# A change to a kernel

A Trainium2 kernel in raw Bass. Each change is traced through the code before it is run; then its result is given, and at the end why.

## The inputs

The reference program's inputs, by name, type and shape:

~~~text
x: float32 [16, 128, 256]
ctx_2048: float32 [16, 128, 256]
L0_attn_w_qkv: float32 [6144, 256]
L0_attn_w_o: float32 [256, 2048]
L0_xattn_Wq: float32 [128, 128]
L0_xattn_bq: float32 [128]
L0_xattn_Wk: float32 [128, 128]
L0_xattn_bk: float32 [128]
L0_xattn_Wv: float32 [128, 128]
L0_xattn_bv: float32 [128]
L0_xattn_Wo: float32 [128, 128]
L0_xattn_bo: float32 [128]
L0_ffn_gate_w: float32 [8, 256]
L0_ffn_shared_gate_w: float32 [1, 256]
L0_ffn_shared_gate_up_w: float32 [1408, 256]
L0_ffn_shared_down_w: float32 [256, 704]
L0_ffn_w13: float32 [8, 352, 256]
L0_ffn_w2: float32 [8, 256, 176]
L1_attn_Ws: float32 [256, 32]
L1_attn_Wa: float32 [256, 32]
L1_attn_Wo: float32 [256, 256]
L1_attn_bo: float32 [256]
L1_xattn_w: float32 [256]
L1_xattn_u: float32 [256]
L1_ffn_norm_w: float32 [256]
L1_ffn_gate_w: float32 [16, 256]
L1_ffn_gate_b: float32 [16]
L1_ffn_w1: float32 [16, 512, 256]
L1_ffn_b1: float32 [16, 512]
L1_ffn_w2: float32 [16, 256, 256]
L1_ffn_b2: float32 [16, 256]
~~~

## The kernel

This version passes the check below. Parts that the changes do not touch are left out, as marked.

~~~python
from contextlib import ExitStack
import concourse.bass as bass
import numpy as np
from concourse import mybir
F32 = mybir.dt.float32
BF16 = mybir.dt.bfloat16
ALU = mybir.AluOpType
ACT = mybir.ActivationFunctionType
AX = mybir.AxisListType
P = 128
B = 16
D = 256
KC = D // P
H = 16
HD = 128
G = 4
HG = H // G
# ... lines 18 to 21 left out
def reached(eng, sem, count):
    if not isinstance(count, int) or count > 0:
        eng.wait_ge(sem, count)
class Room:
# ... lines 26 to 28 left out
    def sb(self, name, shape, dt=F32):
        return self.stack.enter_context(self.nc.sbuf_tensor(f"{self.prefix}_{name}", shape, dt))
    def ps(self, shape):
        bank = self.banks.pop(0)[:]
        return bank if len(shape) == 2 else bank.rearrange("p (a b) -> p a b", a=shape[1])
    def sem(self, name):
        self.taken.append(self.nc.alloc_semaphore(name=f"{self.prefix}_{name}"))
        return self.taken[-1]
    def sems(self, names):
        return [self.sem(n) for n in names.split()]
# ... lines 39 to 43 left out
class RowNorm:
    def __init__(self, nc, room, X, eps):
        self.nc, self.X, self.eps, self.in_loop = nc, X, eps, True
# ... lines 47 to 52 left out
        self.row_ready, self.kept, self.bn_ready, self.moments_ready = room.sems(
            "row_ready row_kept bn_ready moments_ready")
        self.stats_ready, self.root_ready, self.rstd_ready, self.normed = room.sems(
            "stats_ready root_ready rstd_ready normed")
    def put(self, dve, b):
        nc = self.nc
        dve.wait_ge(self.row_ready, b + 1)
        nc.vector.tensor_scalar(self.X[:, bass.ds(b * D, D)], self.row[:], 0.0, None,
                                ALU.add).then_inc(self.kept, 1)
        nc.vector.bn_stats(self.moments[:], self.row[:]).then_inc(self.bn_ready, 1)
        dve.wait_ge(self.bn_ready, b + 1)
        nc.vector.tensor_scalar(self.all_moments[:, bass.ds(b, 1), :].rearrange("p b s -> p (b s)"),
                                self.moments[:], 0.0, None, ALU.add).then_inc(self.moments_ready, 1)
# ... lines 66 to 71 left out
    def scalar_part(self, act):
        act.wait_ge(self.stats_ready, B)
        self.nc.scalar.activation(self.root[:], self.stats[:, :, 1], ACT.Sqrt,
                                  bias=self.eps[:]).then_inc(self.root_ready, 1)
    def vector_part(self, dve):
# ... lines 77 to 80 left out
        dve.wait_ge(self.root_ready, 1)
        nc.vector.reciprocal(self.rstd[:], self.root[:]).then_inc(self.rstd_ready, 1)
        dve.wait_ge(self.rstd_ready, 1)
        if self.in_loop:
            dve.wait_ge(self.kept, B)
        for b in range(B):
# ... lines 87 to 93 stand in the diff
    sin = room.sb("sin", [P, HD])
    mask = room.sb("mask", [P, P])
    xin = room.sb("xin", [P, D])
    xT = room.sb("xT", [P, KC, P])
    t1 = room.sb("t1", [P, 2, GW])
    t2 = room.sb("t2", [P, 2, GW])
# ... lines 100 to 106 left out
    inverse = room.sb("inverse", [P, HG])
    pT = room.sb("pT", [P, HG, P])
    oT = room.sb("oT", [P, HG, P])
    norm = RowNorm(nc, room, X, eps)
# ... lines 111 to 115 left out
    o_ps = room.ps([P, HG, P])
    x_loaded, table_loaded, wo_loaded = room.sems("x_loaded table_loaded wo_loaded")
    w_loaded = [room.sem(f"w_loaded{g}") for g in range(G)]
    xin_ready, xT_done, xT_copied = room.sems("xin_ready xT_done xT_copied")
    made = room.sems("q_made k_made v_made")
# ... lines 121 to 124 left out
    s_made, s_taken, s_max, max_ready, e_ready = room.sems("s_made s_taken s_max max_ready e_ready")
    inv_ready, p_ready, pT_made, pT_copied = room.sems("inv_ready p_ready pT_made pT_copied")
    o_made, oT_copied, wo_done = room.sems("o_made oT_copied wo_done")
    SCALE = float(1.0 / np.sqrt(HD))
    U = B * G
    def sequences(eng, unit, tail):
        for g in range(G):
            unit(0, g)
        with eng.Fori(1, B - 1) as b:
# ... lines 134 to 137 left out
    def live(b, g, back=0):
        return not isinstance(b, int) or 0 <= b * G + g - back < B * G
    def has_next(b):
        return not isinstance(b, int) or b + 1 < B
    with nc.Block() as block:
        @block.sync
        def _(sp):
            sp.dma_start(X[:, 0:D], A["x"][:, 0, :]).then_inc(x_loaded, 16)
            for g in range(G):
                for c in range(KC):
                    sp.dma_start(wqkv[:, c, g], A["wqkv"][:, c, g]).then_inc(w_loaded[g], 16)
            sp.dma_start(wo[:], A["wo"]).then_inc(wo_loaded, 16)
        @block.gpsimd
        def _(pool):
            def unit(b, g):
                u = b * G + g
                for i in range(2):
                    pool.wait_ge(taken[i], u + 1)
                    reached(pool, turned[i], u)
                    nc.gpsimd.tensor_tensor(qk[:, i], t1[:, i], t2[:, i],
                                            ALU.add).then_inc(rotated[i], 1)
                if g == 0 and has_next(b):
                    pool.wait_ge(xT_done, b + 1)
                    nc.gpsimd.tensor_copy(xin[:], X[:, bass.ds((b + 1) * D, D)]).then_inc(xin_ready, 1)
# ... lines 162 to 164 left out
            sequences(pool, unit, 0)
        @block.scalar
        def _(act):
            act.dma_start(cos[:], A["cos"]).then_inc(table_loaded, 16)
            act.dma_start(sin[:], A["sin"]).then_inc(table_loaded, 16)
# ... lines 170 to 175 stand in the diff
            def unit(b, g):
                u = b * G + g
                if live(b, g, 1):
                    for i in range(2):
                        act.wait_ge(turned[i], u)
                        reached(act, s_made, u - 1)
                        nc.scalar.copy(qkT[:, i], turn_ps[:]).then_inc(copied[i], 1)
                if live(b, g, 2):
                    act.wait_ge(pT_made, u - 1)
                    reached(act, o_made, u - 2)
                    nc.scalar.copy(pT[:], pT_ps[:]).then_inc(pT_copied, 1)
                if live(b, g):
                    act.wait_ge(made[2], u + 1)
                    reached(act, o_made, u - 3)
                    nc.scalar.copy(v[:, g], qkv_ps[2][:]).then_inc(taken[2], 1)
                    if g == G - 1 and has_next(b):
                        copy_xT(b + 1)
                if live(b, g, 1):
                    act.wait_ge(max_ready, u)
# ... lines 195 to 199 left out
                if live(b, g, 2):
                    act.wait_ge(o_made, u - 1)
                    reached(act, wo_done, u - 2)
                    nc.scalar.copy(oT[:], o_ps[:]).then_inc(oT_copied, 1)
            copy_xT(0)
            sequences(act, unit, 2)
            norm.scalar_part(act)
        @block.tensor
        def _(pe):
            def turn(i, b, g):
                u = b * G + g
                pe.wait_ge(rotated[i], u)
                if i == 0:
                    reached(pe, copied[1], u - 1)
                    if g == 0 and has_next(b - 1 if isinstance(b, int) else b):
# ... lines 215 to 217 left out
                for h in range(HG):
                    m = nc.tensor.transpose(turn_ps[:, h * HD:(h + 1) * HD],
                                            qk[:, i, h * HD:(h + 1) * HD], ident[:])
# ... lines 221 to 249 left out
            def unit(b, g):
# ... lines 251 to 272 left out
                if live(b, g, 1):
# ... lines 274 to 278 left out
                    m.then_inc(s_made, 1)
                if live(b, g, 2):
                    pe.wait_ge(pT_copied, u - 1)
                    reached(pe, oT_copied, u - 2)
                    for h in range(HG):
                        m = nc.tensor.matmul(o_ps[:, h], v[:, (g - 2) % G, h * HD:(h + 1) * HD],
# ... lines 285 to 289 left out
        def _(dve):
            half = HD // 2
            def rotate(i, b, g):
                u = b * G + g
                src = qkv_ps[i][:].rearrange("p (h e) -> p h e", h=HG)
                a = t1[:, i].rearrange("p (h e) -> p h e", h=HG)
                c = t2[:, i].rearrange("p (h e) -> p h e", h=HG)
                dve.wait_ge(made[i], u + 1)
                reached(dve, rotated[i], u)
                nc.vector.tensor_tensor(a, src, cos[:, None, :].to_broadcast([P, HG, HD]), ALU.mult)
                nc.vector.tensor_tensor(c[:, :, 0:half], src[:, :, half:HD],
                                        sin[:, None, 0:half].to_broadcast([P, HG, half]), ALU.mult)
                nc.vector.tensor_tensor(c[:, :, half:HD], src[:, :, 0:half],
                                        sin[:, None, half:HD].to_broadcast([P, HG, half]),
                                        ALU.mult).then_inc(taken[i], 1)
            def unit(b, g):
                u = b * G + g
                if live(b, g, 2):
                    dve.wait_ge(e_ready, u - 1)
                    nc.vector.reciprocal(inverse[:], total[:]).then_inc(inv_ready, 1)
                    dve.wait_ge(inv_ready, u - 1)
                    nc.vector.tensor_tensor(p[:], p[:], inverse[:, :, None].to_broadcast([P, HG, P]),
                                            ALU.mult).then_inc(p_ready, 1)
# ... lines 313 to 315 left out
                if g == 2 and live(b, g, 6):
                    dve.wait_ge(wo_done, b * G)
                    nc.vector.tensor_tensor(norm.row[:], X[:, bass.ds((b - 1) * D, D)], y_ps[:, 0:D],
                                            ALU.add).then_inc(norm.row_ready, 1)
                    norm.put(dve, b - 1)
                if live(b, g, 1):
                    dve.wait_ge(s_made, u)
                    reached(dve, e_ready, u - 1)
                    nc.vector.scalar_tensor_tensor(s[:], s_ps[:], SCALE,
                                                   mask[:, None, :].to_broadcast([P, HG, P]),
                                                   ALU.mult, ALU.add).then_inc(s_taken, 1)
                    dve.wait_ge(s_taken, u)
                    nc.vector.tensor_reduce(negmax[:], s[:], AX.X, ALU.max, negate=True).then_inc(max_ready, 1)
# ... lines 329 to 335 stand in the diff
    NPAR = 2
# ... lines 337 to 352 stand in the diff
    V = [room.sb(f"V{j}", [P, KC, H, VW]) for j in range(R)]
    negmax = room.sb("negmax", [P, KC, H])
    high = room.sb("high", [P, KC, H], BF16)
    pair = room.sb("pair", [P, KC, NPAR, H])
    shift = room.sb("shift", [NPAR * H, D], BF16)
    pr = [room.sb(f"pr{j}", [P, KC, D]) for j in range(2)]
    oT = room.sb("oT", [P, 4, D])
    inverse = room.sb("inverse", [P, KC, H])
    o = room.sb("o", [P, KC, H, FD])
    onT = room.sb("onT", [P, D])
    norm = RowNorm(nc, room, X, eps)
    a_ps = room.ps([P, KC, D])
    b_ps = room.ps([P, KC, D])
# ... lines 366 to 373 stand in the diff
    high_ready, pair_ready, pair_turned, shift_ready = room.sems("high_ready pair_ready pair_turned shift_ready")
    s_made, p_ready, pv_done = room.sems("s_made p_ready pv_done")
# ... lines 376 to 400 stand in the diff
                for n, m, k in RUNS:
                    rows = slice(n * FD, (n + m) * FD)
                    sp.dma_start(KS[j][rows].rearrange("r h s -> r (h s)"), src[0:m, 1]).then_inc(stacked, 16)
# ... lines 404 to 441 stand in the diff
            def take_qk(b):
                act.wait_ge(qk_made, b + 1)
                reached(act, part2, b)
                nc.scalar.activation(full[:, 0], a_ps[:, 0], ACT.Identity, bias=bq[:], scale=SCALE)
                nc.scalar.activation(full[:, 1], a_ps[:, 1], ACT.Identity,
                                     bias=bias[:, 1:2]).then_inc(qk_taken, 1)
                act.wait_ge(qk_taken, b + 1)
                reached(act, parts_out, b * 16)
                nc.scalar.copy(part[:, 0], full[:]).then_inc(part0, 1)
            def second_part(b):
# ... lines 452 to 485 stand in the diff
            take_qk(0)
            second_part(0)
            rounds(act, work)
# ... lines 489 to 605 stand in the diff
                    nc.vector.tensor_copy(high[:], negmax[:]).then_inc(high_ready, 1)
                    dve.wait_ge(high_ready, r + 1)
# ... lines 608 to 618 stand in the diff
def ffn(nc, room, A, X, ident, eps):
    E, W, SW = 8, 176, 704
    GROUPS = [(e * W, W, e) for e in range(E)] + [(E * W + at, min(256, SW - at), E) for at in range(0, SW, 256)]
    NG = len(GROUPS)
    LAST = [max(p for p in range(-NG, k) if p % NG % 3 == k % 3) + 1 for k in range(NG)]
# ... lines 624 to 629 left out
    R = 2
# ... lines 631 to 642 left out
    inverse = room.sb("inverse", [P, 1])
# ... lines 644 to 649 left out
    norm = RowNorm(nc, room, X, eps)
# ... lines 651 to 655 left out
    w_loaded, down_loaded, ready = room.sems("w_loaded down_loaded ready")
    up_loaded = [room.sem(f"up_loaded{k}") for k in range(NG)]
# ... lines 658 to 660 left out
    r_made, r_taken, r_max, e_ready, r_inv, p_ready = room.sems("r_made r_taken r_max e_ready r_inv p_ready")
# ... lines 662 to 670 left out
    def exists(b):
        return not isinstance(b, int) or 0 <= b < B
    with nc.Block() as block:
# ... lines 674 to 682 left out
        def _(pool):
            def copy(b):
                reached(pool, x_turned, b)
                nc.gpsimd.tensor_copy(xin[:], X[:, bass.ds(b * D, D)]).then_inc(xin_ready, 1)
            def work(r, j):
                if exists(r + 1):
                    copy(r + 1)
# ... lines 690 to 700 left out
            def work(r, j):
                for k in range(NG):
                    n = GROUPS[k][1]
                    if exists(r):
                        act.wait_ge(up_made, r * NG + k + 1)
                        reached(act, gate_ready, r * NG + LAST[k])
                        nc.scalar.activation(th[k % 3][:, 0:n], up_ps[k % 3][:, 0:n],
                                             ACT.Tanh, scale=0.5).then_inc(th_ready, 1)
                    if k < NB and exists(r - 1):
                        act.wait_ge(hT_made, (r - 1) * NB + k + 1)
                        reached(act, down_done, (r - 1) * NB + k - 1)
                        m = 4 if k < NB - 1 else 1
                        nc.scalar.copy(hT[k % 2][:, 0:m], hT_ps[k % 2][:, 0:m]).then_inc(hT_copied, 1)
                    if k == 7 and exists(r + 1):
                        copy_xT(r + 1, 1 - j)
                if exists(r + 1):
                    router_exp(r + 1)
# ... lines 718 to 826 left out
def low_rank_attention(nc, room, A, X, ident, eps):
    RANK = 32
    SCALE = float(1.0 / np.sqrt(np.float32(RANK)))
    R = 4
# ... lines 831 to 841 left out
    inverse = room.sb("inverse", [P, 1])
    pT = [room.sb(f"pT{j}", [P, P]) for j in range(2)]
    oT = [room.sb(f"oT{j}", [P, KC, P]) for j in range(2)]
    xb = [room.sb(f"xb{j}", [P, D]) for j in range(2)]
    norm = RowNorm(nc, room, X, eps)
# ... lines 847 to 850 left out
    o_ps = room.ps([P, 512])
    y_ps = room.ps([P, 512])
    w_loaded, = room.sems("w_loaded")
    xin_ready, x_turned, xT_copied, sa_made, sa_copied = room.sems(
        "xin_ready x_turned xT_copied sa_made sa_copied")
    s_made, s_taken, max_ready, e_ready, inv_ready, p_ready = room.sems(
        "s_made s_taken max_ready e_ready inv_ready p_ready")
    pT_made, pT_copied, o_made, oT_copied, y_made, xb_ready = room.sems(
# ... lines 859 to 868 left out
    def exists(b):
        return not isinstance(b, int) or 0 <= b < B
# ... lines 871 to 880 left out
            def work(r, j):
                if exists(r):
                    reached(pool, o_made, r - R + 1)
                    nc.gpsimd.tensor_copy(xin[j][:], X[:, bass.ds(r * D, D)]).then_inc(xin_ready, 1)
                if exists(r - 5):
                    reached(pool, norm.row_ready, r - 6)
                    nc.gpsimd.tensor_tensor(xb[(j - 5) % 2][:], X[:, bass.ds((r - 5) * D, D)], bo[:],
                                            ALU.add).then_inc(xb_ready, 1)
# ... lines 889 to 984 left out
def wkv(nc, room, A, X, ident, eps):
# ... lines 986 to 1012 left out
    norm = RowNorm(nc, room, X, eps)
# ... lines 1014 to 1016 left out
    w_loaded, cleared, ready = room.sems("w_loaded cleared ready")
    v_loaded = room.sems("v_loaded0 v_loaded1")
    xin_ready, turned, kv_copied = room.sems("xin_ready turned kv_copied")
    o_ready, no_ready, arg_dve, arg_pool, ex_ready = room.sems("o_ready no_ready arg_dve arg_pool ex_ready")
    ev_ready, p_ready, q_ready, enter_ready, old_ready = room.sems("ev_ready p_ready q_ready enter_ready old_ready")
    num_ready, den1_ready, den_ready, inv_ready, y_ready = room.sems("num_ready den1_ready den_ready inv_ready y_ready")
# ... lines 1023 to 1031 left out
    def exists(u):
        return not isinstance(u, int) or 0 <= u < U
# ... lines 1034 to 1040 left out
            def work(r, c, g):
                if exists(r):
                    reached(sp, turned, r - 1)
                    sp.dma_start(vin[c][:], part(A["ctx"], g, c)).then_inc(v_loaded[c], 16)
# ... lines 1045 to 1082 left out
            def work(r, c, g):
                if exists(r):
                    act.wait_ge(turned, r + 1)
                    reached(act, den_ready, r - 1)
                    nc.scalar.copy(k[c][:, :, 1:], k_ps[c][:])
                    nc.scalar.copy(v[c][:], v_ps[c][:]).then_inc(kv_copied, 1)
                    act.wait_ge(arg_dve, r + 1)
                    act.wait_ge(arg_pool, r + 1)
                    reached(act, num_ready, r - 1)
                    nc.scalar.activation(ex[c][:, :, :, 1:].rearrange("p k b t -> p (k b) t"),
                                         arg[c][:].rearrange("p k b t -> p (k b) t"), ACT.Exp).then_inc(ex_ready, 1)
# ... lines 1094 to 1098 left out
            def work(r, c, g):
                if exists(r):
                    pe.wait_ge(xin_ready, r + 1)
                    pe.wait_ge(v_loaded[c], 16 * (g + 1))
                    reached(pe, kv_copied, r - 1)
                    for n in range(BG):
                        nc.tensor.transpose(k_ps[c][:, n], xin[c][:, n], ident[:])
                        m = nc.tensor.transpose(v_ps[c][:, n], vin[c][:, n], ident[:])
                    m.then_inc(turned, 1)
                if exists(r - 2):
                    pe.wait_ge(y_ready, r - 1)
                    reached(pe, added, r - 3)
                    for n in range(BG):
                        m = nc.tensor.transpose(y_ps[c][:, n], y[c][:, n], ident[:])
                    m.then_inc(y_turned, 1)
# ... lines 1114 to 1167 left out
def mixture(nc, room, A, X, ident, eps):
    E, I, TOP = 16, 256, 4
# ... lines 1170 to 1175 left out
    R = 2
# ... lines 1177 to 1198 left out
    inverse = room.sb("inverse", [P, 1])
# ... lines 1200 to 1207 left out
    norm = RowNorm(nc, room, X, eps)
    up_ps = [[room.ps([P, NT]) for h in range(2)] for ic in range(IC)]
    y_ps = [[room.ps([P, 2, D]) for h in range(2)] for j in range(2)]
    x_ps, l_ps, g_ps, b_ps = up_ps[0][0], up_ps[0][1], up_ps[1][0], up_ps[1][1]
    w_loaded, filled, squared, rms_ready, scale_ready = room.sems("w_loaded filled squared rms_ready scale_ready")
# ... lines 1213 to 1216 left out
    nm_ready, chosen_ready, e_ready, kept_ready, total_ready, inv_ready, g_ready, g_kept = room.sems(
# ... lines 1218 to 1230 left out
    def exists(b):
        return not isinstance(b, int) or 0 <= b < B
# ... lines 1233 to 1244 left out
    with nc.Block() as block:
        @block.sync
        def _(sp):
            def load(e, j):
                sp.dma_start(w1[j][:].rearrange("p c i h n -> p (c i h n)"),
                             A["m_w1"][bass.ds(e, 1)].rearrange("o p n -> (o p) n")).then_inc(w1_loaded[j], 16)
                sp.dma_start(w2[j][:].rearrange("p c n -> p (c n)"),
                             A["m_w2"][bass.ds(e, 1)].rearrange("o p n -> (o p) n")).then_inc(w2_loaded[j], 16)
# ... lines 1253 to 1266 left out
            def work(r, j):
                if exists(r - 1):
                    pool.wait_ge(t_copied, r)
                    for c in range(KC):
                        m = nc.gpsimd.tensor_copy(tT[:, bass.ds((r - 1) * P + c * B * P, P)], tT1[1 - j][:, c])
                    m.then_inc(t_kept, 1)
                if exists(r - 3):
                    pool.wait_ge(g_ready, r - 2)
                    nc.gpsimd.tensor_copy(gates[:, bass.ds((r - 3) * E, E)], gates1[1 - j][:]).then_inc(g_kept, 1)
# ... lines 1276 to 1286 left out
            def work(r, j):
                if exists(r - 1):
                    act.wait_ge(t_turned, r)
                    reached(act, t_kept, r - 2)
                    reached(act, l_made, r - 2)
                    for c in range(KC):
                        m = nc.scalar.mul(tT1[1 - j][:, c], x_ps[:, c * P:(c + 1) * P], norm_w[:, c:c + 1])
                    m.then_inc(t_copied, 1)
                if exists(r - 2):
                    act.wait_ge(chosen_ready, r - 1)
                    reached(act, kept_ready, r - 3)
                    nc.scalar.activation(expd[j][:], logits[j][:, 0:E], ACT.Exp, bias=negmax[j][:]).then_inc(e_ready, 1)
                if exists(r - 3):
                    act.wait_ge(g_turned, r - 2)
                    reached(act, b2_made, r - 4)
                    nc.scalar.copy(gT[1 - j][:], g_ps[0:E, 0:P]).then_inc(g_copied, 1)
# ... lines 1303 to 1320 left out
        def _(pe):
# ... lines 1322 to 1343 left out
            def unit(e, tt, j):
                u = e * TT + tt
                if live(e, tt):
                    if tt == 0:
                        half = e // R + 1 if isinstance(e, int) else None
# ... lines 1349 to 1470 left out
def by_feature(w, name):
    if name in "vo":
        return w
    return w.reshape(H, P // H, -1).transpose(1, 0, 2).reshape(w.shape)
def lay_out(t):
# ... lines 1476 to 1483 left out
    return {
        "x": c(t["x"].transpose(1, 0, 2)),
        "ident": np.eye(P, dtype=np.float32),
        "cos": cos, "sin": sin, "mask": band_mask(WINDOW),
        "wqkv": c(t["L0_attn_w_qkv"].reshape(3, G, GW, KC, P).transpose(4, 3, 1, 0, 2)),
        "ctx": c(t["ctx_2048"].transpose(1, 0, 2)).reshape(P, B * D),
# ... lines 1490 to 1506 left out
        "wo": c(t["L0_attn_w_o"].reshape(D, H, P).transpose(2, 1, 0)),
    }
def program(nc, A, out, stages="ABCDEF"):
    with ExitStack() as outer:
        banks = [outer.enter_context(nc.psum_tensor(f"bank{n}", [P, 512], F32)) for n in range(8)]
        room = Room(nc, outer, "all", banks)
# ... lines 1513 to 1519 stand in the diff
                sp.dma_start(ident[:], A["ident"]).then_inc(start, 16)
                sp.wait_ge(start, 16)
            @block.vector
            def _(dve):
                nc.vector.memset(eps[:], EPS).then_inc(made, 1)
                dve.wait_ge(made, 1)
        if stages[0] != "A":
            with nc.Block() as block:
                @block.sync
# ... lines 1529 to 1540 stand in the diff
            def _(sp):
                sp.dma_start(out.rearrange("b t d -> t b d"), X[:].rearrange("p (b d) -> p b d", b=B)).then_inc(stored, 16)
                sp.wait_ge(stored, 16)
def kernel(**inputs):
    import concourse.bacc as bacc
# ... lines 1546 to 1548 left out
    A = {n: nc.dram_tensor(f"in_{n}", a.shape, mybir.dt.from_np(a.dtype), kind="ExternalInput").ap()
         for n, a in arrays.items()}
    out = nc.dram_tensor("out", (B, P, D), F32, kind="ExternalOutput").ap()
    program(nc, A, out)
    r = run_bass_kernel_spmd(nc, [{f"in_{n}": a for n, a in arrays.items()}], core_ids=[0])
    return r.results[0]["out"]
~~~

## The check

Each version is built for the chip and then run in the instruction-level simulator with its race detector on. The run must end, and the outputs must be finite and agree with the reference within bounds. A version can fail by a data race, a semaphore race, a deadlock, NaN or inf, wrong values, a read of memory that it has not written, or a refusal by the build. The simulator fills memory that was never written with NaN and refuses most reads of bytes that still belong to an earlier tile.

## Change 1, to the kernel above

~~~diff
--- before.py
+++ after.py
@@ -87,7 +87,7 @@
             row = self.X[:, b * D:(b + 1) * D]
             nc.vector.tensor_scalar(row, row, self.stats[:, b, 0:1], self.rstd[:, b:b + 1],
                                     ALU.subtract, ALU.mult).then_inc(self.normed, 1)
-def self_attention(nc, room, A, X, ident, eps):
+def self_attention(nc, room, A, X, ident, eps, ctx, ctx_loaded):
     wqkv = room.sb("wqkv", [P, KC, G, 3, GW])
     wo = room.sb("wo", [P, H, D])
     cos = room.sb("cos", [P, HD])
@@ -170,6 +170,7 @@
             act.dma_start(mask[:], A["mask"]).then_inc(table_loaded, 16)
             act.dma_start(X[:, D:B * D].rearrange("p (b d) -> p b d", b=B - 1),
                           A["x"][:, 1:B, :]).then_inc(table_loaded, 16)
+            act.dma_start(ctx[:], A["ctx"]).then_inc(ctx_loaded, 16)
             def copy_xT(b):
                 act.wait_ge(xT_done, b + 1)
                 nc.scalar.copy(xT[:].rearrange("p c t -> p (c t)"), turn_ps[:, 0:D]).then_inc(xT_copied, 1)
@@ -329,7 +330,7 @@
             dve.wait_ge(table_loaded, 64)
             sequences(dve, unit, 3)
             norm.vector_part(dve)
-def cross_attention(nc, room, A, X, ident, eps):
+def cross_attention(nc, room, A, X, ident, eps, ctx, ctx_loaded):
     FD = 8
     RUNS = ((0, 3, 0), (3, 2, 1), (5, 1, 2))
     SHIFT = FD * 6
@@ -337,16 +338,15 @@
     VW = 32
     SCALE = float(1.0 / np.sqrt(P))
     N_STACK = 2 * len(RUNS)
-    NR = 1 + 3 * 3
-    R = 3
+    R = 4
     spread = nc.dram_tensor("spread", [R, 6, P, D], BF16, kind="Internal").ap()
     w = room.sb("w", [P, 4, P])
     bias = room.sb("bias", [P, 4])
     bq = room.sb("bq", [P, 1])
-    ctx = [room.sb(f"ctx{j}", [P, D]) for j in range(R)]
     full = room.sb("full", [P, 2, D])
     rest = room.sb("rest", [P, 2, D])
     part = room.sb("part", [P, 3, 2, D], BF16)
+    cin = [room.sb(f"cin{j}", [P, D]) for j in range(2)]
     QS = [room.sb(f"QS{j}", [P, H, D], BF16) for j in range(R)]
     KS = [room.sb(f"KS{j}", [P, H, D], BF16) for j in range(R)]
     zero = room.sb("zero", [NPAR, H * D], BF16)
@@ -366,8 +366,10 @@
     m_ps = [room.ps([P, KC, D]) for j in range(2)]
     s_ps = [room.ps([P, KC, D]) for j in range(2)]
     o_ps = [room.ps([P, KC, D]) for j in range(2)]
-    w_loaded, ready, ctx_loaded, parts_out, zeroed, stacked, shifted = room.sems(
-        "w_loaded ready ctx_loaded parts_out zeroed stacked shifted")
+    cin_ready = room.sem("cin_ready")
+    w_loaded, zero_ready, v_cleared, parts_out, zeroed, stacked, shifted = room.sems(
+        "w_loaded zero_ready v_cleared parts_out zeroed stacked shifted")
+    cleared = [room.sem(f"cleared{j}") for j in range(R)]
     qk_made, qk_taken, v_made, v_ready = room.sems("qk_made qk_taken v_made v_ready")
     bq_ready, part0, part1, part2, rest0 = room.sems("bq_ready part0 part1 part2 rest0")
     m_made, max_ready = room.sems("m_made max_ready")
@@ -376,25 +378,25 @@
     oT_copied, nat_made, inv_ready, o_ready = room.sems("oT_copied nat_made inv_ready o_ready")
     onT_made, onT_copied, y_made = room.sems("onT_made onT_copied y_made")
     def rounds(eng, work):
-        for r in range(R):
+        for r in range(R - 1):
             work(r, r)
-        with eng.Fori(R, B - R, R) as r:
-            for j in range(R):
-                work(r + j, j)
-        for r in range(B - 1, B + 2):
+        with eng.Fori(R - 1, B - R, R) as r:
+            for n in range(R):
+                work(r + n, (R - 1 + n) % R)
+        for r in range(B - 1, B + 3):
             work(r, r % R)
     def exists(b):
         return not isinstance(b, int) or 0 <= b < B
     with nc.Block() as block:
         @block.sync
         def _(sp):
-            def load(b, j):
-                sp.dma_start(ctx[j][:], A["ctx"][:, bass.ds(b * D, D)]).then_inc(ctx_loaded, 16)
             def stack(b, j):
                 sp.wait_ge(part2, b + 1)
                 sp.dma_start(spread[j].rearrange("n p s -> p n s"),
                              part[:].rearrange("p k i s -> p (k i) s")).then_inc(parts_out, 16)
-                reached(sp, s_made, (b - 2) * H)
+                reached(sp, s_made, (b - 3) * H)
+                if isinstance(b, int) and b < R:
+                    sp.wait_ge(cleared[b], 1)
                 sp.dma_start(QS[j][SHIFT:SHIFT + NPAR].rearrange("n h s -> n (h s)"), zero[:]).then_inc(zeroed, 16)
                 sp.wait_ge(parts_out, 16 * (b + 1))
                 src = spread[j].rearrange("(k i) (d h) s -> k i d (h s)", i=2, d=FD)
@@ -404,38 +406,37 @@
                     sp.dma_start(QS[j][rows].rearrange("r h s -> r (h s)"),
                                  src[k:k + 1, 0].to_broadcast([m, FD, H * D])).then_inc(stacked, 16)
             def work(r, j):
+                if exists(r - 1):
+                    sp.wait_ge(shift_ready, r)
+                    for n in range(NPAR):
+                        sp.dma_start(QS[(j - 1) % R][SHIFT + n:SHIFT + n + 1],
+                                     shift[n * H:(n + 1) * H]).then_inc(shifted, 16)
                 if exists(r + 1):
-                    reached(sp, v_made, r - 1)
-                    sp.wait_ge(w_loaded, 32)
-                    load(r + 1, (j + 1) % R)
                     stack(r + 1, (j + 1) % R)
-                if exists(r):
-                    sp.wait_ge(shift_ready, r + 1)
-                    for n in range(NPAR):
-                        sp.dma_start(QS[j][SHIFT + n:SHIFT + n + 1],
-                                     shift[n * H:(n + 1) * H]).then_inc(shifted, 16)
             sp.dma_start(w[:], A["xw"]).then_inc(w_loaded, 16)
             sp.dma_start(bias[:], A["xbias"]).then_inc(w_loaded, 16)
-            load(0, 0)
-            sp.wait_ge(ready, NR + 1)
+            sp.wait_ge(zero_ready, 1)
             stack(0, 0)
             rounds(sp, work)
         @block.gpsimd
         def _(pool):
-            nc.gpsimd.memset(zero[:], 0.0).then_inc(ready, 1)
-            for j in range(R):
-                nc.gpsimd.memset(V[j][:, :, :, FD:VW], 0.0).then_inc(ready, 1)
-                nc.gpsimd.memset(QS[j][:], 0.0).then_inc(ready, 1)
-                nc.gpsimd.memset(KS[j][:], 0.0).then_inc(ready, 1)
+            nc.gpsimd.memset(zero[:], 0.0).then_inc(zero_ready, 1)
             def split(b):
                 pool.wait_ge(part0, b + 1)
                 nc.gpsimd.tensor_tensor(rest[:], full[:], part[:, 0], ALU.subtract).then_inc(rest0, 1)
                 pool.wait_ge(part1, b + 1)
                 nc.gpsimd.tensor_tensor(part[:, 2], rest[:], part[:, 1], ALU.subtract).then_inc(part2, 1)
             def work(r, j):
+                if isinstance(r, int) and r < R:
+                    nc.gpsimd.memset(V[r][:, :, :, FD + 1:VW], 0.0)
+                    nc.gpsimd.memset(V[r][:, :, :, FD:FD + 1], 1.0).then_inc(v_cleared, 1)
+                if exists(r):
+                    reached(pool, v_made, r - 1)
+                    nc.gpsimd.tensor_copy(cin[j % 2][:], ctx[:, bass.ds(r * D, D)]).then_inc(cin_ready, 1)
                 if exists(r + 1):
                     split(r + 1)
             split(0)
+            pool.wait_ge(ctx_loaded, 16)
             rounds(pool, work)
         @block.scalar
         def _(act):
@@ -452,34 +453,36 @@
                 act.wait_ge(rest0, b + 1)
                 nc.scalar.copy(part[:, 1], rest[:]).then_inc(part1, 1)
             def work(r, j):
-                if exists(r - 2):
-                    act.wait_ge(pv_done, H * (r - 1))
-                    nc.scalar.copy(oT[:, 2:4], o_ps[1][:]).then_inc(oT_copied, 1)
                 for h in range(H):
-                    if exists(r - 1):
-                        act.wait_ge(s_made, (r - 1) * H + h + 1)
-                        reached(act, pv_done, (r - 1) * H + h - 1)
+                    if exists(r - 2):
+                        act.wait_ge(s_made, (r - 2) * H + h + 1)
+                        reached(act, pv_done, (r - 2) * H + h - 1)
                         nc.scalar.activation(pr[h % 2][:], s_ps[h % 2][:], ACT.Exp).then_inc(p_ready, 1)
-                    if h == 4 and exists(r - 2):
-                        act.wait_ge(onT_made, r - 1)
+                    if h == 1 and exists(r - 3):
+                        act.wait_ge(pv_done, H * (r - 2))
+                        nc.scalar.copy(oT[:, 2:4], o_ps[1][:]).then_inc(oT_copied, 1)
+                    if h == 1 and exists(r + 1):
+                        take_qk(r + 1)
+                    if h == 3 and exists(r + 1):
+                        second_part(r + 1)
+                    if h == 5 and exists(r - 1):
+                        act.wait_ge(pair_turned, r)
+                        reached(act, shifted, 32 * (r - 1))
+                        nc.scalar.copy(shift[:], a_ps[0:NPAR * H, 1]).then_inc(shift_ready, 1)
+                    if h == 8 and exists(r - 3):
+                        act.wait_ge(onT_made, r - 2)
                         nc.scalar.activation(onT[:], a_ps[:, 0], ACT.Identity,
                                              bias=bias[:, 2:3]).then_inc(onT_copied, 1)
-                    if h == 9 and exists(r - 1):
-                        act.wait_ge(pv_done, H * (r - 1) + H // 2)
+                    if h == 9 and exists(r - 2):
+                        act.wait_ge(pv_done, H * (r - 2) + H // 2)
                         nc.scalar.copy(oT[:, 0:2], o_ps[0][:]).then_inc(oT_copied, 1)
-                    if h == 7 and exists(r + 1):
-                        take_qk(r + 1)
-                    if h == 9 and exists(r + 1):
-                        second_part(r + 1)
-                    if h == 11 and exists(r):
+                    if h == 13 and exists(r):
                         act.wait_ge(v_made, r + 1)
+                        if isinstance(r, int) and r < R:
+                            act.wait_ge(v_cleared, r + 1)
                         nc.scalar.copy(V[j][:, :, :, 0:FD],
                                        b_ps[:].rearrange("p c (o e) -> p c o e", o=2)[:, :, 0].rearrange(
                                            "p c (h e) -> p c h e", h=H)).then_inc(v_ready, 1)
-                    if h == 13 and exists(r):
-                        act.wait_ge(pair_turned, r + 1)
-                        reached(act, shifted, 32 * r)
-                        nc.scalar.copy(shift[:], a_ps[0:NPAR * H, 1]).then_inc(shift_ready, 1)
             act.wait_ge(w_loaded, 32)
             nc.scalar.mul(bq[:], bias[:, 0:1], SCALE).then_inc(bq_ready, 1)
             act.wait_ge(bq_ready, 1)
@@ -489,117 +492,125 @@
             norm.scalar_part(act)
         @block.tensor
         def _(pe):
-            def project_qk(b, j):
-                pe.wait_ge(ctx_loaded, 16 * (b + 1))
-                if isinstance(b, int) and b == 0:
-                    pe.wait_ge(w_loaded, 32)
+            def project_qk(b):
                 nc.tensor.matmul(a_ps[:, 0], w[:, 0], X[:, bass.ds(b * D, D)], start=True, stop=True)
-                nc.tensor.matmul(a_ps[:, 1], w[:, 1], ctx[j][:], start=True, stop=True).then_inc(qk_made, 1)
-            def work(r, j):
-                i = (j - 1) % R
+                nc.tensor.matmul(a_ps[:, 1], w[:, 1], ctx[:, bass.ds(b * D, D)], start=True,
+                                 stop=True).then_inc(qk_made, 1)
+            def attend(r, i, h):
+                if h == 0:
+                    pe.wait_ge(v_ready, r - 1)
+                if h % (H // 2) == 0:
+                    half = 2 * h // H
+                    reached(pe, oT_copied, 2 * (r - 3) + 1 + half)
+                pe.wait_ge(p_ready, (r - 2) * H + h + 1)
+                q = h % 4 * VW
+                for c in range(KC):
+                    m = nc.tensor.matmul(o_ps[h // 8][q:q + VW, h // 4 % 2], V[i][:, c, h], pr[h % 2][:, c],
+                                         start=(c == 0), stop=(c == KC - 1))
+                m.then_inc(pv_done, 1)
+            def work(r, j):
+                i = (j - 2) % R
                 for h in range(H):
-                    if exists(r - 1):
+                    if exists(r - 2):
                         if h == 0:
-                            pe.wait_ge(shifted, 32 * r)
-                        reached(pe, p_ready, (r - 1) * H + h - 1)
+                            pe.wait_ge(shifted, 32 * (r - 1))
+                        reached(pe, p_ready, (r - 2) * H + h - 1)
                         for c in range(KC):
                             m = nc.tensor.matmul(s_ps[h % 2][:, c], KS[i][:, h, c * P:(c + 1) * P],
                                                  QS[i][:, h], start=True, stop=True)
                         m.then_inc(s_made, 1)
-                    if h < H // 2 and exists(r):
+                    if exists(r):
                         if h == 0:
                             pe.wait_ge(zeroed, 16 * (r + 1))
                             pe.wait_ge(stacked, 16 * N_STACK * (r + 1))
-                        for g in (2 * h, 2 * h + 1):
-                            reached(pe, max_ready, r * H + g - 1)
-                            for c in range(KC):
-                                m = nc.tensor.matmul(m_ps[g % 2][:, c], QS[j][:, g, c * P:(c + 1) * P],
-                                                     KS[j][:, g], start=True, stop=True)
-                            m.then_inc(m_made, 1)
-                    if exists(r - 2):
-                        if h == 0:
-                            pe.wait_ge(oT_copied, 2 * (r - 1))
-                            if exists(r - 1):
-                                pe.wait_ge(shift_ready, r)
-                                pe.wait_ge(v_ready, r)
-                            else:
-                                pe.wait_ge(norm.row_ready, r - 2)
-                            for c, to in enumerate((a_ps, b_ps)):
-                                for k in range(4):
-                                    m = nc.tensor.transpose(to[:].rearrange("p c s -> p (c s)")[:, k * P:(k + 1) * P],
-                                                            oT[:, k, c * P:(c + 1) * P], ident[:])
-                            m.then_inc(nat_made, 1)
-                        if h == 3:
-                            pe.wait_ge(o_ready, r - 1)
-                            for c in range(KC):
-                                m = nc.tensor.transpose(a_ps[:, 0, c * P:(c + 1) * P],
-                                                        o[:, c].rearrange("p h d -> p (h d)"), ident[:])
-                            m.then_inc(onT_made, 1)
-                        if h == 5:
-                            pe.wait_ge(onT_copied, r - 1)
-                            nc.tensor.matmul(b_ps[:, 0], w[:, 3], onT[:], start=True, stop=True).then_inc(y_made, 1)
-                    if h == 6 and exists(r + 1):
-                        project_qk(r + 1, (j + 1) % R)
-                    if h == 9:
-                        if exists(r):
-                            reached(pe, norm.row_ready, r - 1)
-                            pe.wait_ge(ctx_loaded, 16 * (r + 1))
-                            for c in range(KC):
-                                m = nc.tensor.matmul(b_ps[:, c, 0:P], ctx[j][:, c * P:(c + 1) * P], w[:, 2],
-                                                     start=True, stop=True)
-                            m.then_inc(v_made, 1)
-                    if h == 12 and exists(r):
-                        pe.wait_ge(pair_ready, r + 1)
+                        reached(pe, max_ready, r * H + h - 1)
+                        for c in range(KC):
+                            m = nc.tensor.matmul(m_ps[h % 2][:, c], QS[j][:, h, c * P:(c + 1) * P],
+                                                 KS[j][:, h], start=True, stop=True)
+                        m.then_inc(m_made, 1)
+                    if h == 0 and exists(r + 1):
+                        reached(pe, onT_copied, r - 3)
+                        reached(pe, shift_ready, r - 1)
+                        project_qk(r + 1)
+                    if h == 3 and exists(r - 3):
+                        pe.wait_ge(oT_copied, 2 * (r - 2))
                         if exists(r + 1):
+                            pe.wait_ge(qk_taken, r + 2)
+                        elif r > B:
+                            pe.wait_ge(onT_copied, r - 3)
+                            pe.wait_ge(norm.row_ready, r - 3)
+                        if exists(r - 1):
+                            pe.wait_ge(v_ready, r)
+                        for c, to in enumerate((a_ps, b_ps)):
+                            for k in range(4):
+                                m = nc.tensor.transpose(to[:].rearrange("p c s -> p (c s)")[:, k * P:(k + 1) * P],
+                                                        oT[:, k, c * P:(c + 1) * P], ident[:])
+                        m.then_inc(nat_made, 1)
+                    if h == 5 and exists(r - 1):
+                        pe.wait_ge(pair_ready, r)
+                        if exists(r - 3):
+                            pe.wait_ge(o_ready, r - 2)
+                        else:
                             pe.wait_ge(qk_taken, r + 2)
                         for c in range(KC):
                             m = nc.tensor.transpose(a_ps[0:NPAR * H, 1, c * P:(c + 1) * P],
                                                     pair[:, c].rearrange("p n h -> p (n h)"), ident[:])
                         m.then_inc(pair_turned, 1)
-                    if exists(r - 1):
+                    if h == 6 and exists(r - 3):
+                        pe.wait_ge(o_ready, r - 2)
+                        for c in range(KC):
+                            m = nc.tensor.transpose(a_ps[:, 0, c * P:(c + 1) * P],
+                                                    o[:, c].rearrange("p h d -> p (h d)"), ident[:])
+                        m.then_inc(onT_made, 1)
+                    if h == 9 and exists(r - 3):
+                        pe.wait_ge(onT_copied, r - 2)
+                        nc.tensor.matmul(b_ps[:, 0], w[:, 3], onT[:], start=True, stop=True).then_inc(y_made, 1)
+                    if h == 12 and exists(r):
+                        reached(pe, norm.row_ready, r - 2)
+                        pe.wait_ge(cin_ready, r + 1)
+                        for c in range(KC):
+                            m = nc.tensor.matmul(b_ps[:, c, 0:P], cin[j % 2][:, c * P:(c + 1) * P], w[:, 2],
+                                                 start=True, stop=True)
+                        m.then_inc(v_made, 1)
+                    if exists(r - 2):
                         if h >= 1:
                             attend(r, i, h - 1)
                         if h == H - 1:
                             attend(r, i, h)
-            def attend(r, i, h):
-                if h == 0:
-                    pe.wait_ge(v_ready, r)
-                if h in (0, H // 2):
-                    reached(pe, oT_copied, 2 * (r - 2) + (1 if h else 0))
-                pe.wait_ge(p_ready, (r - 1) * H + h + 1)
-                q = h % 4 * VW
-                for c in range(KC):
-                    m = nc.tensor.matmul(o_ps[h // 8][q:q + VW, h // 4 % 2], V[i][:, c, h], pr[h % 2][:, c],
-                                         start=(c == 0), stop=(c == KC - 1))
-                m.then_inc(pv_done, 1)
-            pe.wait_ge(ready, NR + 1)
-            project_qk(0, 0)
+            pe.wait_ge(w_loaded, 32)
+            pe.wait_ge(ctx_loaded, 16)
+            project_qk(0)
             rounds(pe, work)
         @block.vector
         def _(dve):
+            def natural(r, j):
+                dve.wait_ge(nat_made, r - 2)
+                s4 = [src[:].rearrange("p c s -> p (c s)").rearrange("p (h e) -> p h e", h=H) for src in (a_ps, b_ps)]
+                for c in range(KC):
+                    nc.vector.reciprocal(inverse[:, c], s4[c][:, :, FD]).then_inc(inv_ready, 1)
+                for c in range(KC):
+                    dve.wait_ge(inv_ready, 2 * (r - 2) - 1 + c)
+                    m = nc.vector.tensor_tensor(o[:, c], s4[c][:, :, 0:FD],
+                                                inverse[:, c, :, None].to_broadcast([P, H, FD]), ALU.mult)
+                m.then_inc(o_ready, 1)
             def work(r, j):
                 for g in range(H):
                     if exists(r):
                         dve.wait_ge(m_made, r * H + g + 1)
+                        if g == 0:
+                            reached(dve, pair_ready, r)
                         nc.vector.tensor_reduce(negmax[:, :, g], m_ps[g % 2][:], AX.X, ALU.max,
                                                 negate=True).then_inc(max_ready, 1)
-                    if g == 2 and exists(r - 2):
-                        dve.wait_ge(nat_made, r - 1)
-                        for c, src in enumerate((a_ps, b_ps)):
-                            s4 = src[:].rearrange("p c s -> p (c s)").rearrange("p (h e) -> p h e", h=H)
-                            nc.vector.reciprocal(inverse[:, c], s4[:, :, FD]).then_inc(inv_ready, 1)
-                        for c, src in enumerate((a_ps, b_ps)):
-                            s4 = src[:].rearrange("p c s -> p (c s)").rearrange("p (h e) -> p h e", h=H)
-                            dve.wait_ge(inv_ready, 2 * (r - 1) - 1 + c)
-                            m = nc.vector.tensor_tensor(o[:, c], s4[:, :, 0:FD],
-                                                        inverse[:, c, :, None].to_broadcast([P, H, FD]), ALU.mult)
-                        m.then_inc(o_ready, 1)
-                    if g == 13 and exists(r - 2):
-                        dve.wait_ge(y_made, r - 1)
+                    if g == 3 and exists(r - 3):
+                        natural(r, j)
+                    if g == 10 and exists(r - 3):
+                        dve.wait_ge(y_made, r - 2)
                         nc.vector.scalar_tensor_tensor(norm.row[:], b_ps[:, 0], bias[:, 3:4],
-                                                       X[:, bass.ds((r - 2) * D, D)], ALU.add,
+                                                       X[:, bass.ds((r - 3) * D, D)], ALU.add,
                                                        ALU.add).then_inc(norm.row_ready, 1)
-                        norm.put(dve, r - 2)
+                        norm.put(dve, r - 3)
+                    if isinstance(r, int) and r == 0 and g in (0, 5, 10):
+                        clear(g // 5 + 1)
                 if exists(r):
                     dve.wait_ge(max_ready, (r + 1) * H)
                     reached(dve, pair_turned, r)
@@ -608,11 +619,10 @@
                     nc.vector.tensor_copy(pair[:, :, 0], high[:])
                     nc.vector.tensor_tensor(pair[:, :, 1], negmax[:], high[:],
                                             ALU.subtract).then_inc(pair_ready, 1)
-            dve.wait_ge(ready, NR)
-            for j in range(R):
-                nc.vector.memset(V[j][:, :, :, FD:FD + 1], 1.0)
-                m = nc.vector.memset(KS[j][32:64], 1.0)
-            m.then_inc(ready, 1)
+            def clear(n):
+                nc.vector.memset(QS[n][:].rearrange("p h s -> p (h s)").bitcast(F32), 0.0)
+                nc.vector.memset(KS[n][:], 1.0).then_inc(cleared[n], 1)
+            clear(0)
             dve.wait_ge(w_loaded, 32)
             rounds(dve, work)
             norm.vector_part(dve)
@@ -1513,7 +1523,8 @@
         X = room.sb("X", [P, B * D])
         ident = room.sb("ident", [P, P])
         eps = room.sb("eps", [P, 1])
-        start, made, stored = room.sems("start made stored")
+        ctx = room.sb("ctx", [P, B * D])
+        start, made, stored, ctx_loaded = room.sems("start made stored ctx_loaded")
         with nc.Block() as block:
             @block.sync
             def _(sp):
@@ -1529,12 +1540,14 @@
                 def _(sp):
                     sp.dma_start(X[:].rearrange("p (b d) -> p b d", b=B), A["x"]).then_inc(start, 16)
                     sp.wait_ge(start, 32)
+                    sp.dma_start(ctx[:], A["ctx"]).then_inc(ctx_loaded, 16)
+                    sp.wait_ge(ctx_loaded, 16)
         for letter, stage in (("A", self_attention), ("B", cross_attention), ("C", ffn),
                               ("D", low_rank_attention), ("E", wkv), ("F", mixture)):
             if letter in stages:
                 with ExitStack() as stack:
                     own = Room(nc, stack, letter, banks)
-                    stage(nc, own, A, X, ident, eps)
+                    stage(nc, own, A, X, ident, eps, *((ctx, ctx_loaded) if letter in "AB" else ()))
                     own.close()
         with nc.Block() as block:
             @block.sync
~~~

### Trace

**1. Hunks in order.**
- `self_attention` gets `ctx, ctx_loaded`. Its scalar queue loads `ctx` (`[P, B*D]`, 16 KiB per partition).
- `cross_attention`: R goes 3 to 4, so `QS`, `KS`, `V` and `spread` get four slots. The `ctx{j}` tiles go and `cin` (two slots) comes in.
- Semaphore `ready` and the count `NR` go; `zero_ready`, `v_cleared`, `cleared[j]` and `cin_ready` arrive.
- `rounds` has a new prologue, loop and tail. Attention moves to lag 2, output to lag 3.
- sync: shift DMAs move to lag 1, and `cleared` waits are added.
- gpsimd: V memsets move inside `work`, and the `cin` copy is added.
- scalar, tensor, vector: slots h are rearranged over `a_ps`, `b_ps`, `o_ps`. `natural` and `clear` are new.
- `program` allocates `ctx` and loads it when stage A is skipped.

**2. ctx.** The load increments `ctx_loaded` by 16. In stage B both readers wait: `pe.wait_ge(ctx_loaded, 16)` and `pool.wait_ge(ctx_loaded, 16)`. The shape matches `reshape(P, B * D)`. The semaphore belongs to the outer room, so closing stage A does not take it. Stage B space: QS 32, KS 32, V 16, zero 8, X 16 and ctx 16 KiB, plus about 25 KiB more, far below the limit. Totals for the other stages cannot be formed from the printed lines.

**3. rounds.** The prologue gives r = 0, 1, 2 as Python ints. `Fori(3, 12, 4)` gives 3, 7, 11, so r+n covers 3 to 14, with slots (3+n)%4 = 3, 0, 1, 2. The tail gives ints 15 to 18. Lag 3 reaches 15 at r=18, and block r=3 is the first with r-3=0. Coverage and slots are right. Round 3 is handled only with a loop variable, never with an int.

**4. First trips of sync.** `stack(0,0)` waits `cleared[0]`. `stack(r+1)` for r=0, 1, 2 has int b=1, 2, 3 and waits `cleared[1..3]`. DVE calls `clear(g // 5 + 1)` at g=0, 5, 10 of round 0, giving 1, 2, 3. All four slots of QS and KS are covered. KS rows 48 and up hold 1.0 against QS zeros, except the two shift rows, which need 1.0. Values hold.

**5. Reuse of QS[j].** Block b waits `s_made >= (b-3)*16`, so block b-4 has been scored. `spread[j]` is rewritten before that wait, but `shift_ready >= r` with b=r+1 was met earlier. It follows the maxima of block b-2, which follow its stacked count. Reuse is ordered.

**6. V initialisation.** The writer is `if isinstance(r, int) and r < R:` with `memset(V[r][:, :, :, FD + 1:VW], 0.0)` and the memset of column FD to 1.0. By step 3 the ints are 0, 1, 2, 15, 16, 17, 18, and those below 4 are 0, 1, 2. Does anything else clear V[3]? DVE's old loop `nc.vector.memset(V[j][:, :, :, FD:FD + 1], 1.0)` is removed, and so is the pool loop over all j. `clear(n)` touches only QS and KS. The scalar copy writes `V[j][:, :, :, 0:FD]`, columns 0 to 7. So columns 8 to 31 of V[3] have no writer.

The reader is `attend` at round 5, i=(5-2)%4=3: `nc.tensor.matmul(o_ps[...], V[i][:, c, h], ...)` takes all 32 columns of each head. Column 8 is the row-sum column whose reciprocal divides the output. This read happens on every schedule.

**7. What V[3] holds.** Stage B before V[3]: 11 KiB of small tiles (w, full, rest, part, cin), QS 32, KS 32, zero 8, V[0..2] 12, so it starts near 95 KiB past the common tiles. Stage A printed: wqkv 48, wo 16, tables 1.5, xin and xT 2, t1 and t2 8, pT and oT 4. Its omitted lines hold qk, qkT, v, s and p, whose shapes suggest about 20 KiB more. The range probably falls on tiles of stage A, so the bytes belong to an earlier tile. If not, they are NaN.

**8. Pool details.** The first of the two V memsets carries no increment. Each core takes its next instruction after its own share of the last, so completion of the second on all cores covers the first. `cin[j % 2]` at r waits `v_made >= r-1`, meaning block r-2 has been consumed. Two slots suffice.

**9. a_ps bank.** At h=5 PE transposes the pair into `a_ps[0:32, 1]`, then scalar copies it into `shift`. At h=6 from round 3, PE writes `a_ps[:, 0]` after only `pe.wait_ge(o_ready, r - 2)`. Is the shift copy ordered before it? PE's h=6 score wait is p_ready (r-2)*16+5, covering exps 0 to 4. The scalar shift copy comes after exp 5. `attend(…, 5)`, which needs exp 5, follows the h=6 transposes. So nothing orders them. The bytes are disjoint, but bank and quadrant 0 are shared, which the Trainium skill's PSUM page describes as a collision even for disjoint columns. It depends on timing: attend(4), two score and two maximum matmuls stand between the transposes, against one exp and a short copy.

**10. Other PSUM uses.** `project_qk(r+1)` waits `onT_copied` r-3 and `shift_ready` r-1. The h=3 transposes wait `qk_taken` r+2 and `v_ready` r. The y matmul at h=9 waits `onT_copied`, and v at h=12 waits `row_ready` r-2. `o_ps[0]` needs oT_copied 2(r-3)+1 and `o_ps[1]` one more, matching scalar's copies at h=9 and h=1. These are ordered.

**11. Deadlock.** Round 3: PE h=0 needs shift_ready 2, from scalar round 2, h=5. PE h=3 needs qk_taken 5, which scalar gives at h=1 after qk_made 5 at PE h=0. DVE's `natural` at g=3 follows its reduction, so PE h=5 proceeds. Tail r=18: oT_copied 32 comes from scalar h=1. No cycle appears.

**12. Weighing.** The V[3] fault is certain on every schedule and breaks the run at round 5. The a_ps bank overlap comes at round 3 but depends on timing or on how the detector treats disjoint bytes. The forecast is a refusal of the read of V[3] by the matmul.

Verdict before the run: it reads memory that it has not written, or goes out of bounds (chance of passing: 4 in 100).

### Result

The version failed with a data race.

~~~text
PsumBankConflict: PSUM bank conflict (core 0): Activation READ(bank0) and the earlier PE WRITE(bank0) both use PSUM bank 0, partitions 0-31, and nothing orders them: the earlier instruction is PE instruction #2182 and engine Activation is only synchronized with PE instructions through #2174.
Prior Instruction I-2794 :  PE Matmult out=[dt.float32@bank0_set+128:[[512, 128], [1, 128]]] in=[dt.float32@all_ident_set:[[128, 128], [1, 128]], dt.float32@B_o_set+128:[[256, 128], [1, 128]]] start_tensor_calc=True stop_tensor_calc=True is_transpose=True tile_size=(128, 128) tile_position=(0, 0)  update:S[B_onT_made]++1
Current Instruction I-1811 : ACT TensorCopy wait:S[B_shifted]>=R[Activation_tmp_1808] out=[dt.bfloat16@B_shift_set:[[256, 32], [1, 256]]] in=[dt.float32@bank0_set+256:[[512, 32], [1, 256]]]  update:S[B_shift_ready]++1
~~~

## Trying a fix

Step 9 found this: ACT's copy of `a_ps[0:NPAR * H, 1]` (bank0+256) is unordered with PE #2182, the `onT_made` transpose; #2174 is the pair transpose. PE must wait for `shift_ready` there. Step 6's unset `V[3]` is mended too, with ACT's `v_cleared` wait.

~~~diff
--- before.py
+++ after.py
@@ -428,7 +428,8 @@
                 nc.gpsimd.tensor_tensor(part[:, 2], rest[:], part[:, 1], ALU.subtract).then_inc(part2, 1)
             def work(r, j):
-                if isinstance(r, int) and r < R:
-                    nc.gpsimd.memset(V[r][:, :, :, FD + 1:VW], 0.0)
-                    nc.gpsimd.memset(V[r][:, :, :, FD:FD + 1], 1.0).then_inc(v_cleared, 1)
+                if isinstance(r, int) and r < R - 1:
+                    for n in range(r, R if r == R - 2 else r + 1):
+                        nc.gpsimd.memset(V[n][:, :, :, FD + 1:VW], 0.0)
+                        nc.gpsimd.memset(V[n][:, :, :, FD:FD + 1], 1.0).then_inc(v_cleared, 1)
                 if exists(r):
                     reached(pool, v_made, r - 1)
@@ -480,5 +481,5 @@
                         act.wait_ge(v_made, r + 1)
                         if isinstance(r, int) and r < R:
-                            act.wait_ge(v_cleared, r + 1)
+                            act.wait_ge(v_cleared, R if r == R - 2 else r + 1)
                         nc.scalar.copy(V[j][:, :, :, 0:FD],
                                        b_ps[:].rearrange("p c (o e) -> p c o e", o=2)[:, :, 0].rearrange(
@@ -559,4 +560,6 @@
                     if h == 6 and exists(r - 3):
                         pe.wait_ge(o_ready, r - 2)
+                        if exists(r - 1):
+                            pe.wait_ge(shift_ready, r)
                         for c in range(KC):
                             m = nc.tensor.transpose(a_ps[:, 0, c * P:(c + 1) * P],
~~~

`shift_ready` reaches r at scalar h=5 of round r, which needs only scores and `attend` calls that PE issued by its own h=5, so the wait closes the overlap without a cycle. Rounds 17 and 18 skip it. Round 2 clears `V[2]` and `V[3]`, making `v_cleared` 4 before `v_ready` 3, hence before round 5 reads `V[3]`. The remaining risk is another unordered access that the first stop hid, perhaps in left-out lines. Chance of passing: 84 in 100.

The patched version passed the check.

The run confirms that no race or unset read remains under the check; the patched version was not run on a chip. The patch cures the fault and gives up the overlap of the shift copy with the `onT` transposes. No run tested the `V[3]` hunks alone. The forecast's "which needs only scores and `attend` calls" is false: scalar's h=5 also needs `act.wait_ge(pair_turned, r)`, sync's `shifted`, and, through `second_part` at h=3, pool's `rest0`.

## Why change 1 failed

The deciding rule is the one the Trainium skill's PSUM page gives: PE writing while ScalarE reads the same bank and quadrant collides, even at disjoint columns. Before the change, the `onT` transposes at h=3 stood behind `pe.wait_ge(shift_ready, r)` at h=0. A chip that overlaps the two accesses reports an error and may return wrong data. The runs did not test this.

The trace in hindsight. Step 9 correctly concluded "So nothing orders them". Step 12 then demoted the pair as something that "depends on timing or on how the detector treats disjoint bytes". The check has a race detector that judges ordering, and the PSUM page applies the rule by bank and quadrant, so missing order was enough. Step 12's own numbers put this at round 3, ahead of the `V[3]` read at round 5, so its claim that the `V[3]` fault "breaks the run at round 5" was false for this run.

Step 6's `V[3]` fault is real by the printed lines: among the rounds that exist as ints, `r < R` meets 0, 1 and 2. The patched version clears `V[3]` in round 2. How the fault would have failed was not run.

To carry over. When PSUM work is moved to other slots of a software pipeline, check that every two accesses by different engines to the same bank and quadrant are still ordered, by a direct wait or through a chain of waits. Reads and writes both count, and so do disjoint columns. The number of instructions that lie between two accesses does not order them.
